# Moving the leading-part copy of the first expert's hidden activations from the Scalar engine to the Vector engine

A Trainium2 kernel in raw Bass, reviewed for correctness before it was run.

## The reference

~~~python
import numpy as np
import jax
import jax.numpy as jnp
def _softmax(x, axis=-1):
    return jax.nn.softmax(x, axis=axis)
def _gelu(x):
    return jax.nn.gelu(x, approximate=True)
def _silu(x):
    return jax.nn.silu(x)
def _sigmoid(x):
    return jax.nn.sigmoid(x)
def _layernorm(x, axis=-1, eps=1e-05):
    m = jnp.mean(x, axis=axis, keepdims=True)
    v = jnp.var(x, axis=axis, keepdims=True)
    return (x - m) / jnp.sqrt(v + eps)
def _scatter_add(tgt, idx, src, axis=0):
    return tgt.at[idx].add(src)
def _segment_sum(src, seg, n):
    return jax.ops.segment_sum(src, seg, n)
kernel_name = 'mk_flamingo_gated_d1_seqx_r8_c07e05'
def setup_inputs(seed: int=0):
    np.random.seed(seed)
    _w = jnp.asarray
    def _rec_inputs():
        import jax
        import jax.numpy as jnp
        _rk = jax.random.key(seed)
        x = 7.22e-05 + 1 * jax.random.normal(jax.random.fold_in(_rk, 1), (16, 56, 128), jnp.float32)
        _lenS = 56 - jax.random.randint(jax.random.fold_in(_rk, 7), (16,), 0, max(1, 56 // 4) + 1, jnp.int32)
        _lenS2 = 1500 - jax.random.randint(jax.random.fold_in(_rk, 8), (16,), 0, max(1, 1500 // 4) + 1, jnp.int32)
        _ctx_1024P = jax.random.normal(jax.random.fold_in(_rk, 11), (16, 16, 128), jnp.float32)
        _ctx_1024c = jax.random.dirichlet(jax.random.fold_in(_rk, 511), 0.3 * jnp.ones((16,), jnp.float32), (16, 1500))
        _ctx_1024t = jnp.einsum('bsk,bkd->bsd', _ctx_1024c, _ctx_1024P)
        _ctx_1024t = _ctx_1024t * jax.lax.rsqrt(jnp.mean(jnp.square(_ctx_1024t)) + 1e-12) * 0.953939
        ctx_1024 = 4.13588e-05 + 0.999923 * (_ctx_1024t + 0.3 * jax.random.normal(jax.random.fold_in(_rk, 611), (16, 1500, 128), jnp.float32))
        _g = jax.random.normal(jax.random.fold_in(_rk, 9001), (2, 1), jnp.float32)
        _g = jnp.sign(_g) * jnp.maximum(jnp.abs(_g), 1.0) + (_g == 0) * 1.0
        g_xattn = _g[0]
        g_ffn = _g[1]
        return (x, ctx_1024, g_xattn, g_ffn)
    x, ctx_1024, g_xattn, g_ffn = _rec_inputs()
    def _L0_xattn_setup():
        import jax, jax.numpy as jnp
        import numpy as np
        import math
        D_MODEL = 128
        NHEAD = 16
        FACTOR = 1
        B, L = (2, 512)
        def _autocorr_forward(query, key, value, Wq, bq, Wk, bk, Wv, bv, Wo, bo):
            Bq, Lq, d = query.shape
            Lk = key.shape[1]
            H = NHEAD
            Dk = d // H
            Q = (query @ Wq + bq).reshape(Bq, Lq, H, Dk).transpose(0, 2, 1, 3)
            K = (key @ Wk + bk).reshape(Bq, Lk, H, Dk).transpose(0, 2, 1, 3)
            V = (value @ Wv + bv).reshape(Bq, Lk, H, Dk).transpose(0, 2, 1, 3)
            if Lk > Lq:
                K = K[:, :, :Lq, :]
                V = V[:, :, :Lq, :]
            elif Lq > Lk:
                pad = [(0, 0), (0, 0), (0, Lq - Lk), (0, 0)]
                K = jnp.pad(K, pad)
                V = jnp.pad(V, pad)
            Lloc = Lq
            Qf = jnp.fft.rfft(Q, axis=2)
            Kf = jnp.fft.rfft(K, axis=2)
            corr = jnp.fft.irfft(Qf * jnp.conj(Kf), n=Lloc, axis=2)
            corr_mean = corr.mean(axis=-1)
            top_k = min(max(1, int(FACTOR * math.log(Lloc + 1))), Lloc)
            w, idx = jax.lax.top_k(corr_mean, top_k)
            w = jax.nn.softmax(w, axis=-1)
            ar = jnp.arange(Lloc)
            shifted = (ar[None, None, None, :] + idx[..., None]) % Lloc
            rolled = jnp.take_along_axis(V[:, :, None, :, :], shifted[..., None], axis=3)
            out = jnp.einsum('bhk,bhkld->bhld', w, rolled)
            out = out.transpose(0, 2, 1, 3).reshape(Bq, Lq, d)
            return out @ Wo + bo
        key = jax.random.key(seed)
        ks = jax.random.split(key, 12)
        s = 0.02
        inp = {'query': jax.random.normal(ks[0], (B, L, D_MODEL), dtype=jnp.float32), 'key': jax.random.normal(ks[1], (B, L, D_MODEL), dtype=jnp.float32), 'value': jax.random.normal(ks[2], (B, L, D_MODEL), dtype=jnp.float32), 'Wq': jax.random.normal(ks[3], (D_MODEL, D_MODEL), dtype=jnp.float32) * s, 'bq': jnp.zeros((D_MODEL,), dtype=jnp.float32), 'Wk': jax.random.normal(ks[4], (D_MODEL, D_MODEL), dtype=jnp.float32) * s, 'bk': jnp.zeros((D_MODEL,), dtype=jnp.float32), 'Wv': jax.random.normal(ks[5], (D_MODEL, D_MODEL), dtype=jnp.float32) * s, 'bv': jnp.zeros((D_MODEL,), dtype=jnp.float32), 'Wo': jax.random.normal(ks[6], (D_MODEL, D_MODEL), dtype=jnp.float32) * s, 'bo': jnp.zeros((D_MODEL,), dtype=jnp.float32)}
        return inp
    _L0_xattn_all = _L0_xattn_setup()
    _L0_xattn_in = {k: v for k, v in _L0_xattn_all.items() if k in ('Wq', 'bq', 'Wk', 'bk', 'Wv', 'bv', 'Wo', 'bo')}
    del _L0_xattn_all
    def _L0_ffn_setup():
        import jax, jax.numpy as jnp
        import numpy as np
        from jax import lax
        D = 128
        H = 512
        E = 8
        TOPK = 2
        key = jax.random.key(seed)
        ks = jax.random.split(key, 7)
        s = 0.02
        return {'x': jax.random.normal(ks[0], (2, 256, D), dtype=jnp.float32), 'W1': jax.random.normal(ks[1], (E, D, H), dtype=jnp.float32) * s, 'b1': jnp.zeros((E, H), dtype=jnp.float32), 'W2': jax.random.normal(ks[2], (E, H, D), dtype=jnp.float32) * s, 'b2': jnp.zeros((E, D), dtype=jnp.float32), 'Wr': jax.random.normal(ks[3], (D, E), dtype=jnp.float32) * s, 'br': jnp.zeros((E,), dtype=jnp.float32)}
    _L0_ffn_all = _L0_ffn_setup()
    _L0_ffn_in = {k: v for k, v in _L0_ffn_all.items() if k in ('W1', 'b1', 'W2', 'b2', 'Wr', 'br')}
    del _L0_ffn_all
    return {'x': x, 'ctx_1024': ctx_1024, 'g_xattn': g_xattn, 'g_ffn': g_ffn, 'L0_xattn_Wq': _L0_xattn_in['Wq'], 'L0_xattn_bq': _L0_xattn_in['bq'], 'L0_xattn_Wk': _L0_xattn_in['Wk'], 'L0_xattn_bk': _L0_xattn_in['bk'], 'L0_xattn_Wv': _L0_xattn_in['Wv'], 'L0_xattn_bv': _L0_xattn_in['bv'], 'L0_xattn_Wo': _L0_xattn_in['Wo'], 'L0_xattn_bo': _L0_xattn_in['bo'], 'L0_ffn_W1': _L0_ffn_in['W1'], 'L0_ffn_b1': _L0_ffn_in['b1'], 'L0_ffn_W2': _L0_ffn_in['W2'], 'L0_ffn_b2': _L0_ffn_in['b2'], 'L0_ffn_Wr': _L0_ffn_in['Wr'], 'L0_ffn_br': _L0_ffn_in['br']}
def reference(x, ctx_1024, g_xattn, g_ffn, L0_xattn_Wq, L0_xattn_bq, L0_xattn_Wk, L0_xattn_bk, L0_xattn_Wv, L0_xattn_bv, L0_xattn_Wo, L0_xattn_bo, L0_ffn_W1, L0_ffn_b1, L0_ffn_W2, L0_ffn_b2, L0_ffn_Wr, L0_ffn_br):
    import jax
    import jax.numpy as jnp
    def _L0_xattn_ref(query, key, value, Wq, bq, Wk, bk, Wv, bv, Wo, bo):
        import jax, jax.numpy as jnp
        import numpy as np
        import math
        D_MODEL = 128
        NHEAD = 16
        FACTOR = 1
        B, L = (2, 512)
        def _autocorr_forward(query, key, value, Wq, bq, Wk, bk, Wv, bv, Wo, bo):
            Bq, Lq, d = query.shape
            Lk = key.shape[1]
            H = NHEAD
            Dk = d // H
            Q = (query @ Wq + bq).reshape(Bq, Lq, H, Dk).transpose(0, 2, 1, 3)
            K = (key @ Wk + bk).reshape(Bq, Lk, H, Dk).transpose(0, 2, 1, 3)
            V = (value @ Wv + bv).reshape(Bq, Lk, H, Dk).transpose(0, 2, 1, 3)
            if Lk > Lq:
                K = K[:, :, :Lq, :]
                V = V[:, :, :Lq, :]
            elif Lq > Lk:
                pad = [(0, 0), (0, 0), (0, Lq - Lk), (0, 0)]
                K = jnp.pad(K, pad)
                V = jnp.pad(V, pad)
            Lloc = Lq
            Qf = jnp.fft.rfft(Q, axis=2)
            Kf = jnp.fft.rfft(K, axis=2)
            corr = jnp.fft.irfft(Qf * jnp.conj(Kf), n=Lloc, axis=2)
            corr_mean = corr.mean(axis=-1)
            top_k = min(max(1, int(FACTOR * math.log(Lloc + 1))), Lloc)
            w, idx = jax.lax.top_k(corr_mean, top_k)
            w = jax.nn.softmax(w, axis=-1)
            ar = jnp.arange(Lloc)
            shifted = (ar[None, None, None, :] + idx[..., None]) % Lloc
            rolled = jnp.take_along_axis(V[:, :, None, :, :], shifted[..., None], axis=3)
            out = jnp.einsum('bhk,bhkld->bhld', w, rolled)
            out = out.transpose(0, 2, 1, 3).reshape(Bq, Lq, d)
            return out @ Wo + bo
        return _autocorr_forward(query, key, value, Wq, bq, Wk, bk, Wv, bv, Wo, bo)
    def _L0_ffn_ref(x, W1, b1, W2, b2, Wr, br):
        import jax, jax.numpy as jnp
        import numpy as np
        from jax import lax
        D = 128
        H = 512
        E = 8
        TOPK = 2
        B, S, _ = x.shape
        xf = x.reshape(-1, D)
        logits = xf @ Wr + br
        topv, _ = lax.top_k(logits, TOPK)
        thresh = topv[:, TOPK - 1:TOPK]
        masked = jnp.where(logits >= thresh, logits, -jnp.inf)
        weights = jax.nn.softmax(masked, axis=-1)
        h = jax.nn.gelu(jnp.einsum('td,edh->eth', xf, W1) + b1[:, None, :], approximate=False)
        expert_out = jnp.einsum('eth,ehd->etd', h, W2) + b2[:, None, :]
        out = jnp.einsum('etd,te->td', expert_out, weights)
        return out.reshape(B, S, D)
    x = x + jnp.tanh(g_xattn[0]) * _L0_xattn_ref(_layernorm(x, axis=-1), ctx_1024, ctx_1024, L0_xattn_Wq, L0_xattn_bq, L0_xattn_Wk, L0_xattn_bk, L0_xattn_Wv, L0_xattn_bv, L0_xattn_Wo, L0_xattn_bo)
    x = x + jnp.tanh(g_ffn[0]) * _L0_ffn_ref(_layernorm(x, axis=-1), L0_ffn_W1, L0_ffn_b1, L0_ffn_W2, L0_ffn_b2, L0_ffn_Wr, L0_ffn_br)
    return x
_drawn_inputs = setup_inputs
def setup_inputs(seed=0):
    import zlib
    import numpy as np
    out = dict(_drawn_inputs(seed))
    spreads = {'L0_xattn_bq': (0.0, 2.0),
     'L0_xattn_bk': (0.0, 2.0),
     'L0_xattn_bv': (0.0, 0.413),
     'L0_xattn_bo': (0.0, 0.1),
     'L0_ffn_b1': (0.0, 0.498),
     'L0_ffn_b2': (0.0, 0.1),
     'L0_ffn_br': (0.0, 0.1)}
    factors = {'L0_xattn_Wq': 8.416, 'L0_xattn_Wk': 8.621}
    for name, (base, spread) in spreads.items():
        noise = np.random.default_rng([zlib.crc32(name.encode()), seed]).standard_normal(out[name].shape)
        drawn = base * np.exp(spread * noise) if base else spread * noise
        out[name] = jnp.asarray(drawn.astype(out[name].dtype))
    for name, factor in factors.items():
        out[name] = (out[name] * factor).astype(out[name].dtype)
    return out
~~~

## The kernel before

This version passed the check below.

Parts that the change does not touch are left out, as marked.

~~~python
from contextlib import ExitStack
import numpy as np
import concourse.bass as bass
from concourse import mybir
F32 = mybir.dt.float32
F32R = mybir.dt.float32r
BF16 = mybir.dt.bfloat16
ALU = mybir.AluOpType
ACT = mybir.ActivationFunctionType
AX = mybir.AxisListType
B, L, D = 16, 56, 128
NH = 16
DK = D // NH
TOP = 4
LF = L + 8 - TOP
FILL, TAKEN = 3.0e38, -3.0e38
E, H = 8, 512
ROUTES = 3
HC = H // D
RING = 3
FILL = 13
SLOTS = 3
NT = B // 2
PT = 2 * L
NF = L // 2 + 1
SP = 2 * NF
PS = 2 * SP
HT = NT // 2
HS = HT * PS
TOK = HT * PT
EPS = 1e-5
A_FWD = 0
TAB_A = A_FWD + PS
B_SUM = 0
B_INV = B_SUM + NH
B_MASK = B_INV + L
B_FWD1 = B_MASK + 2 * NH
B_IOTA = B_FWD1 + SP
B_OUT = B_IOTA + L
B_ID = B_OUT + PT
B_REP = B_ID + D
B_OWN = B_REP + D
TAB_B = B_OWN + NT
P_B2, P_B1, P_WR = 0, E, E + E * HC
PCOLS = P_WR + E
def tables():
# ... lines 47 to 67 left out
def build(nc, x, tab_ctx, w_attn, bias_rows, gates, shared_rows, cols, w_experts, tab_b, out, route_dram):
    with ExitStack() as stack:
        def sb(name, shape, dt=F32):
            return stack.enter_context(nc.sbuf_tensor(name, shape, dt))
        def sem(name):
            return stack.enter_context(nc.semaphore(name))
# ... lines 74 to 135 left out
        wel = sb("wel", [D, E, 2, H], F32R)
        hid = prod[:, :, :, :].rearrange("p k a s -> p (k a s)")[:, 0:4 * TOK].rearrange("p (s a t) -> p s a t", s=2, a=2)
        hidh = sb("hidh", [D, SLOTS, 2, TOK], F32R)
        hidl = sb("hidl", [D, SLOTS, 2, TOK], F32R)
        scaled = kf[:, :, 0, 0:TOK]
        acc = cf[:, :, 0:TOK]
        x2t = xf[:, :, 0:TOK]
        o_sb = vf[:, :, 1, 0:TOK]
        bank = stack.enter_context(nc.psum_tensor("bank", [D, 8, 512], F32))
# ... lines 145 to 170 left out
        lead_s, lead_p, we_split = sem("weights_lead_by_scalar"), sem("weights_lead_by_pool"), sem("weights_split")
        h_mm, gelu_ok, hid_hi, hid_ok = sem("hidden_products"), sem("gelu_done"), sem("hidden_lead"), sem("hidden_split")
        x2t_mm, x2t_ok, x2_in = sem("x2_turned"), sem("x2_turned_in_sbuf"), sem("x2_in_the_sum")
        y_expert, scaled_ok, acc_ok = sem("expert_products"), sem("expert_taken"), sem("experts_summed")
        sum_ok, stored = sem("sum_complete"), sem("stored")
        BY_VECTOR = (2, 3)
        LEAD_BY_SCALAR, EARLY = 2, 3
        PIECE = 128
        LAST = E * HC - 1
# ... lines 180 to 183 left out
        def normalised(i, times):
# ... lines 185 to 188 left out
            return xn_s, times * 2 * by_scalar[0] + half * by_scalar[times] + j - BY_VECTOR[times] + 1
        def unit(n, half):
            if n < HC:
                return n + 1 + HC * half
            return n + HC + 1 + (half if n == LAST else 0)
        SPLITS = [2 * (H // PIECE if e < EARLY else 1) for e in range(E)]
        def split(experts):
            return sum(SPLITS[:experts])
        BOTH = slice(0, 2)
        HALF = (slice(0, 1), slice(1, 2))
        def add_products(engine, products, out_, done):
            p = products.rearrange("p k (b s f) -> p b k s f", s=2, f=NF)
            engine.tensor_tensor(spectra(out_), p[:, :, :, 0, :], p[:, :, :, 1, :], ALU.add).then_inc(done, 1)
        block = stack.enter_context(nc.Block())
        @block.sync
        def _(sp):
            mid = TAB_A + HT * D
            sp.dma_start(x_sb[:, 0:HT, :], x[:, 0:HT, :]).then_inc(in_x[0], 16)
            sp.dma_start(ta_c[:, 0:mid], tab_ctx[:, 0:mid]).then_inc(in_c[0], 16)
            sp.dma_start(wa_sb[:, :, :], w_attn).then_inc(in_wa, 16)
            sp.dma_start(tb[:, :], tab_b).then_inc(in_tb, 16)
            def load_expert(e):
                if e >= RING:
                    sp.wait_ge(we_split, split(e - RING + 1))
                sp.dma_start(we_sb[:, e % RING, :, :], w_experts[e]).then_inc(in_we[e], 16)
            for e in range(RING + EARLY):
                load_expert(e)
            sp.wait_ge(route_sb, 2)
            sp.dma_start(route_dram, route_t[:, :, :]).then_inc(route_out, 16)
            sp.wait_ge(route_out, 16)
            for e in range(E):
                if e >= ROUTES:
                    sp.wait_ge(scaled_ok, 2 * (e - ROUTES + 1))
                sp.dma_start(route_b[:, e % ROUTES, :, :], route_dram[e:e + 1].broadcast_to([D, 2, TOK])).then_inc(in_route[e], 16)
                if e >= 1 and e + RING + EARLY - 1 < E:
                    load_expert(e + RING + EARLY - 1)
            for half in range(2):
                sp.wait_ge(sum_ok, half + 1)
                sp.dma_start(out[:, half, :], o_sb[:, half, :]).then_inc(stored, 16)
            sp.wait_ge(stored, 32)
        @block.gpsimd
        def _(gp):
            gp.dma_start(rows_sb[:, :, :], bias_rows).then_inc(in_rows, 16)
            gp.memset(minus_half[:, :], -0.5).then_inc(half_ok, 1)
            gp.wait_ge(half_ok, 1)
            def invert(times, half):
                tiles = slice(half * HT, (half + 1) * HT)
                gp.wait_ge(var_ok, 2 * times + half + 1)
                gp.tensor_tensor(rstd[:, tiles], var[:, tiles], minus_half[:, :], ALU.pow).then_inc(rstd_ok, 1)
            def rest(e, k):
                for at in range(0, H, PIECE):
                    gp.tensor_tensor(wel[:, e, k, at:at + PIECE], we_sb[:, e % RING, k, at:at + PIECE],
                                     weh[:, e, k, at:at + PIECE].bitcast(F32), ALU.subtract).then_inc(we_split, 1)
            def residual(half):
                tiles = slice(half * HT, (half + 1) * HT)
                gp.wait_ge(in_x[half], 16)
                gp.tensor_tensor(xres[:, tiles, :], x_sb[:, tiles, :], shared[:, 0:D].unsqueeze(1).broadcast_to([PT, HT, D]),
                                 ALU.add).then_inc(xres_ok, 1)
            invert(0, 0)
            invert(0, 1)
            gp.wait_ge(in_shared, 16)
            gp.wait_ge(tanh_ok, 1)
            gp.tensor_scalar(shared[:, 0:D], shared[:, 0:D], tanh_g[0:PT, 0:1], None, ALU.mult).then_inc(pool, 1)
            gp.wait_ge(pool, 1)
            residual(0)
            residual(1)
            gp.wait_ge(in_tb, 16)
            gp.tensor_scalar(centre[:, :], ident, 1.0 / D, None, ALU.subtract).then_inc(centre_ok, 1)
            for e in range(LEAD_BY_SCALAR):
                gp.wait_ge(in_we[e], 16)
                for k in range(2):
                    gp.wait_ge(lead_s, 2 * e + k + 1)
                    rest(e, k)
            def lead(e, k):
                gp.tensor_copy(weh[:, e, k, :], we_sb[:, e % RING, k, :]).then_inc(lead_p, 1)
                gp.wait_ge(lead_p, 2 * (e - LEAD_BY_SCALAR) + k + 1)
            for e in range(LEAD_BY_SCALAR, EARLY):
                gp.wait_ge(in_we[e], 16)
                for k in range(2):
                    lead(e, k)
                    rest(e, k)
            invert(1, 0)
            invert(1, 1)
            gp.wait_ge(route_ok, 1)
            def add_expert(e):
                for half in range(2):
                    gp.wait_ge(scaled_ok, 2 * e + half + 1)
                    gp.tensor_tensor(acc[:, half, :], acc[:, half, :], scaled[:, half, :], ALU.add).then_inc(acc_ok, 1)
                    if e == 1:
                        gp.wait_ge(x2t_ok, half + 1)
                        gp.wait_ge(acc_ok, half + 1)
                        gp.tensor_tensor(acc[:, half, :], acc[:, half, :], x2t[:, half, :], ALU.add).then_inc(x2_in, 1)
                        gp.wait_ge(x2_in, half + 1)
            for e in range(EARLY, E):
                gp.wait_ge(in_we[e], 16)
                for k in range(2):
                    lead(e, k)
                    gp.tensor_tensor(wel[:, e, k, :], we_sb[:, e % RING, k, :], weh[:, e, k, :].bitcast(F32),
                                     ALU.subtract).then_inc(we_split, 1)
                if e >= 5:
                    add_expert(e - 4)
            for e in range(E - 4, E - 1):
                add_expert(e)
        @block.scalar
        def _(act):
            act.dma_start(x_sb[:, HT:NT, :], x[:, HT:NT, :]).then_inc(in_x[1], 16)
            act.dma_start(ta_c[:, TAB_A + HT * D:], tab_ctx[:, TAB_A + HT * D:]).then_inc(in_c[1], 16)
            act.preload_act_table(ACT.Exp)
            act.dma_start(g_sb[:, :], gates.broadcast_to([D, 2])).then_inc(in_g, 16)
            act.dma_start(shared[:, :], shared_rows.broadcast_to([PT, D + E])).then_inc(in_shared, 16)
            act.dma_start(col_sb[:, :], cols).then_inc(in_cols, 16)
            def normalise(src, times, half):
                act.wait_ge(norm_ok, 2 * times + half + 1)
                if times == 1:
                    act.wait_ge(x2_ok, half + 1)
                for i in range(half * HT + BY_VECTOR[times], (half + 1) * HT):
                    act.activation(xn[:, i, :], src[:, i, :], ACT.Identity, bias=shift[:, i:i + 1],
                                   scale=rstd[:, i:i + 1]).then_inc(xn_s, 1)
            def context_spectra(half):
                act.wait_ge(c_spec, half + 1)
                act.copy(cf[:, half, :], bank[:, half, 0:HS]).then_inc(cf_ok, 1)
            def x_spectra(half):
                act.wait_ge(x_spec, half + 1)
                act.copy(xf[:, half, :], bank[:, 2 + half, 0:HS]).then_inc(xf_ok, 1)
            def take(projected, first, spectrum, negated, done, half):
                act.wait_ge(projected, half + 1)
                src, changed = bank[:, first + half, 0:HS], spectra(spectrum[:, half, 1, :])
                act.copy(spectrum[:, half, 0, :], src)
                act.copy(changed[:, :, negated, :], spectra(src)[:, :, 1 - negated, :])
                act.activation(changed[:, :, 1 - negated, :], spectra(src)[:, :, negated, :], ACT.Copy,
                               scale=-1.0).then_inc(done, 1)
            def lead(e, k):
                act.wait_ge(in_we[e], 16)
                act.copy(weh[:, e, k, :], we_sb[:, e % RING, k, :]).then_inc(lead_s, 1)
            def exponentials(t):
                act.wait_ge(ntop_ok, t + 1)
                act.activation(cexp[:, t, :], corr_sb[:, t, 0:L], ACT.Exp, bias=ntop[:, t:t + 1]).then_inc(cexp_ok, 1)
            def weights_turned(t):
                act.wait_ge(wt_mm, t + 1)
                act.copy(wtau_t[:, t, :], bank[0:L, 6 + t, 0:D]).then_inc(wt_ok, 1)
            def gated(half):
                act.wait_ge(y_mm, half + 1)
                act.activation(y_sb[:, half * HT:(half + 1) * HT, :], tiled(bank[0:PS, 4 + half, :]), ACT.Copy,
                               scale=tanh_g[0:PS, 0:1]).then_inc(y_ok, 1)
            def attended(half):
                act.wait_ge(stat_ok, NT + HT * (half + 1))
                act.copy(x2[:, half * HT:(half + 1) * HT, :], tiled(bank[0:PT, half, :])).then_inc(x2_ok, 1)
            def attended_turned(half):
                act.wait_ge(x2t_mm, half + 1)
                act.copy(x2t[:, half, :], bank[:, 4 + half, 0:TOK]).then_inc(x2t_ok, 1)
            def lead_of_tokens(half):
                act.wait_ge(xt_mm, half + 1)
                act.copy(xth[:, half, :], bank[:, 6 + half, 0:TOK]).then_inc(xth_ok, 1)
            def gelu(n, halves):
                last = halves.stop - 1
                act.wait_ge(h_mm, unit(n, last))
                if n >= 2:
                    act.wait_ge(hid_ok, unit(n - 2, last))
                act.activation(hid[:, n % 2, halves, :], bank[:, 2 * (n % 2):2 * (n % 2) + 2, 0:TOK][:, halves, :], ACT.Gelu,
                               bias=col_sb[:, P_B1 + n:P_B1 + n + 1]).then_inc(gelu_ok, 1)
            def lead_of_hidden(n, halves):
                last = halves.stop - 1
                act.wait_ge(gelu_ok, unit(n, last))
                if n >= SLOTS:
                    act.wait_ge(y_expert, unit(n - SLOTS, last))
                act.copy(hidh[:, n % SLOTS, halves, :], hid[:, n % 2, halves, :]).then_inc(hid_hi, 1)
            def chunk(n, halves):
                gelu(n, halves)
                lead_of_hidden(n, halves)
            act.wait_ge(in_g, 16)
            act.activation(tanh_g[:, :], g_sb[:, :], ACT.Tanh).then_inc(tanh_ok, 1)
            normalise(x_sb, 0, 0)
            context_spectra(0)
            context_spectra(1)
            normalise(x_sb, 0, 1)
            x_spectra(0)
            take(k_proj, 4, kf, 1, k_ok, 0)
            x_spectra(1)
            take(k_proj, 4, kf, 1, k_ok, 1)
            lead(0, 0)
            lead(0, 1)
            take(v_proj, 0, vf, 0, v_ok, 0)
            exponentials(0)
            take(v_proj, 0, vf, 0, v_ok, 1)
            weights_turned(0)
            lead(1, 0)
            exponentials(1)
            lead(1, 1)
            weights_turned(1)
            act.preload_act_table(ACT.Gelu)
            gated(0)
            attended(0)
            act.wait_ge(wrc_mm, 1)
            act.copy(wrc[:, :], bank[:, 6, 0:E]).then_inc(wrc_ok, 1)
            gated(1)
            normalise(x2, 1, 0)
            attended_turned(0)
            lead_of_tokens(0)
            attended(1)
            attended_turned(1)
            chunk(0, HALF[0])
            gelu(1, HALF[0])
            normalise(x2, 1, 1)
            lead_of_hidden(1, HALF[0])
            gelu(2, HALF[0])
            lead_of_tokens(1)
            lead_of_hidden(2, HALF[0])
            chunk(3, HALF[0])
            chunk(0, HALF[1])
            chunk(1, HALF[1])
            act.wait_ge(ldif_ok, 1)
            act.activation(ltanh[:, :, :], ldif[:, :, :], ACT.Tanh, scale=0.5).then_inc(ltanh_ok, 1)
            chunk(2, HALF[1])
            chunk(3, HALF[1])
            for n in range(HC, LAST):
                chunk(n, BOTH)
            chunk(LAST, HALF[0])
            chunk(LAST, HALF[1])
        @block.vector
        def _(ve):
            count = [0]
            def mark(instruction):
                count[0] += 1
                instruction.then_inc(dve, 1)
            def settle():
                ve.wait_ge(dve, count[0])
            def link(instruction):
                mark(instruction)
                settle()
            def moments(src, half):
                for i in range(HT):
                    ve.bn_stats(stat[:, half * HT + i, :], src[:, i, :]).then_inc(stat_ok, 1)
            def variances(times, half):
                tiles = slice(half * HT, (half + 1) * HT)
                ve.wait_ge(stat_ok, NT * times + HT * (half + 1))
                for i in range(half * HT, (half + 1) * HT):
                    mark(ve.bn_aggr(mv[:, i, :], stat[:, i, :]))
                settle()
                ve.tensor_scalar(var[:, tiles], mv[:, tiles, 1], EPS, None, ALU.add).then_inc(var_ok, 1)
            def normalise(src, times, half):
                tiles = slice(half * HT, (half + 1) * HT)
                ve.wait_ge(rstd_ok, 2 * times + half + 1)
                ve.scalar_tensor_tensor(out=shift[:, tiles], in0=mv[:, tiles, 0], scalar=-1.0, in1=rstd[:, tiles],
                                        op0=ALU.mult, op1=ALU.mult).then_inc(norm_ok, 1)
                if times == 1:
                    ve.wait_ge(x2_ok, half + 1)
                    ve.wait_ge(x_spec, half + 1)
                for i in range(half * HT, half * HT + BY_VECTOR[times]):
                    ve.tensor_scalar(xn[:, i, :], src[:, i, :], mv[:, i, 0:1], rstd[:, i:i + 1],
                                     ALU.subtract, ALU.mult).then_inc(xn_v, 1)
            def multiply(a, pair, products, multiplied):
                return ve.tensor_tensor(products, a.unsqueeze(1).broadcast_to([D, 2, HS]), pair, ALU.mult).then_inc(multiplied, 1)
            def scores(half):
                ve.wait_ge(q_proj, half + 1)
                ve.wait_ge(k_ok, half + 1)
                multiply(bank[:, 6 + half, 0:HS], kf[:, half, :, :], prod[:, half, :, :], qk_mul)
                ve.wait_ge(qk_mul, half + 1)
                add_products(ve, prod[:, half, :, :], qk[:, half, :], qk_ok)
            def head_sums(half):
                ve.wait_ge(heads, half + 1)
                tiles = slice(half * HT, (half + 1) * HT)
                ve.tensor_tensor(rsb[:, tiles, :].rearrange("p i (n h) -> p i n h", n=2),
                                 bank[0:PS, 2 + half, 0:HT * NH].rearrange("p (i h) -> p i h", h=NH)
                                 .unsqueeze(2).broadcast_to([PS, HT, 2, NH]),
                                 tb[0:PS, B_MASK:B_MASK + 2 * NH].rearrange("p (n h) -> p n h", n=2)
                                 .unsqueeze(1).broadcast_to([PS, HT, 2, NH]), ALU.mult).then_inc(rsb_ok, 1)
            def shift_weights(t):
                ve.wait_ge(corr, t + 1)
                mark(ve.max(top8[:, t, :], bank[:, 4 + t, 0:L]))
                mark(ve.tensor_copy(corr_sb[:, t, 0:L], bank[:, 4 + t, 0:L]))
                settle()
                ve.tensor_scalar(ntop[:, t:t + 1], top8[:, t, 0:1], -1.0, None, ALU.mult).then_inc(ntop_ok, 1)
                link(ve.memset(top8[:, t, TOP:8], FILL))
                link(ve.match_replace(taken[:, t, :], top8[:, t, :], corr_sb[:, t, :], TAKEN))
                ve.wait_ge(cexp_ok, t + 1)
                ve.scalar_tensor_tensor(out=wraw[:, t, :], in0=taken[:, t, 0:L], scalar=TAKEN, in1=cexp[:, t, :],
                                        op0=ALU.is_equal, op1=ALU.mult).then_inc(wraw_ok, 1)
            def weight_sum(t):
                ve.wait_ge(wraw_ok, t + 1)
                link(ve.tensor_reduce(wsum[:, t:t + 1], wraw[:, t, :], AX.X, ALU.add))
                mark(ve.reciprocal(winv[:, t:t + 1], wsum[:, t:t + 1]))
            def own_columns(t):
                settle()
                ve.wait_ge(ws_mm, t + 1)
                ve.scalar_tensor_tensor(out=wown[:, t, :, :], in0=bank[:, 4 + t, 0:SP].unsqueeze(1).broadcast_to([D, NT, SP]),
                                        scalar=winv[:, t:t + 1],
                                        in1=tb[:, B_OWN:B_OWN + NT].unsqueeze(2).broadcast_to([D, NT, SP]),
                                        op0=ALU.mult, op1=ALU.mult).then_inc(wown_ok, 1)
            def weighted(half):
                ve.wait_ge(wrep, half + 1)
                ve.wait_ge(v_ok, half + 1)
                multiply(bank[:, 2 + half, 0:HS], vf[:, half, :, :], tw[:, half, :, :], of_mul)
            def output_spectra(half):
                ve.wait_ge(of_mul, half + 1)
                add_products(ve, tw[:, half, :, :], of[:, half, :], of_ok)
            def rest_of_tokens(half):
                ve.wait_ge(xth_ok, half + 1)
                ve.tensor_tensor(xtl[:, half, :], bank[:, 6 + half, 0:TOK], xth[:, half, :].bitcast(F32), ALU.subtract).then_inc(xt_ok, 1)
            def rest_of_hidden(n, halves):
                last = halves.stop - 1
                ve.wait_ge(hid_hi, unit(n, last))
                if n >= SLOTS:
                    ve.wait_ge(y_expert, unit(n - SLOTS, last))
                ve.tensor_tensor(hidl[:, n % SLOTS, halves, :], hid[:, n % 2, halves, :],
                                 hidh[:, n % SLOTS, halves, :].bitcast(F32), ALU.subtract).then_inc(hid_ok, 1)
            def logit_differences():
                ve.wait_ge(in_shared, 16)
                ve.wait_ge(logit_mm, 2)
                link(ve.tensor_tensor(logit[:, :, :].rearrange("p (h i) e -> p h i e", h=2),
                                      bank[0:PT, 4:6, 0:HT * E].rearrange("p h (i e) -> p h i e", e=E),
                                      rstd[:, :].rearrange("p (h i) -> p h i", h=2).unsqueeze(3).broadcast_to([PT, 2, HT, E]), ALU.mult))
                link(ve.tensor_tensor(logit[:, :, :], logit[:, :, :], shared[:, D:D + E].unsqueeze(1).broadcast_to([PT, NT, E]), ALU.add))
                for i in range(NT):
                    mark(ve.max(ltop[:, i, :], logit[:, i, :]))
                settle()
                ve.tensor_tensor(ldif[:, :, :], ltop[:, :, 0:1].broadcast_to([PT, NT, E]), logit[:, :, :],
                                 ALU.subtract).then_inc(ldif_ok, 1)
                mark(ve.tensor_tensor(lmask[:, :, :], logit[:, :, :], ltop[:, :, 1:2].broadcast_to([PT, NT, E]), ALU.is_ge))
            def chosen():
                ve.wait_ge(ltanh_ok, 1)
                mark(ve.tensor_scalar(lnum[:, :, :], ltanh[:, :, :], -1.0, 1.0, ALU.mult, ALU.add))
                link(ve.tensor_scalar(lden[:, :, :], ltanh[:, :, :], 1.0, None, ALU.add))
                link(ve.reciprocal(lrec[:, :, :], lden[:, :, :]))
                mark(ve.tensor_tensor(lexp[:, :, :], lnum[:, :, :], lrec[:, :, :], ALU.mult))
            def routes():
                settle()
                link(ve.tensor_tensor(lexp[:, :, :], lexp[:, :, :], lmask[:, :, :], ALU.mult))
                link(ve.tensor_reduce(lsum[:, :], lexp[:, :, :], AX.X, ALU.add))
                link(ve.reciprocal(linv[:, :], lsum[:, :]))
                ve.scalar_tensor_tensor(out=route[:, :, :], in0=lexp[:, :, :], scalar=tanh_g[0:PT, 1:2],
                                        in1=linv[:, :].unsqueeze(2).broadcast_to([PT, NT, E]),
                                        op0=ALU.mult, op1=ALU.mult).then_inc(route_ok, 1)
            def take_expert(e, half):
                ve.wait_ge(y_expert, unit(HC * e + HC - 1, half))
                if e >= 2:
                    ve.wait_ge(acc_ok, 2 * (e - 2) + half + 1)
                ve.wait_ge(in_route[e], 16)
                into = acc if e == 0 else scaled
                ve.scalar_tensor_tensor(out=into[:, half, :], in0=bank[:, 6 - 2 * (e % 2) + half, 0:TOK],
                                        scalar=col_sb[:, P_B2 + e:P_B2 + e + 1], in1=route_b[:, e % ROUTES, half, :],
                                        op0=ALU.add, op1=ALU.mult).then_inc(scaled_ok, 1)
            ve.memset(filler[:, :], 0.0).then_inc(warm_ok, 1)
            ve.memset(dc[:, :], float(L)).then_inc(dc_ok, 1)
            for t in range(2):
                ve.memset(corr_sb[:, t, L:LF], FILL)
            ve.wait_ge(in_x[0], 16)
            moments(x_sb[:, 0:HT, :], 0)
            variances(0, 0)
            ve.wait_ge(in_x[1], 16)
            moments(x_sb[:, HT:NT, :], 1)
            variances(0, 1)
            normalise(x_sb, 0, 0)
            normalise(x_sb, 0, 1)
            ve.wait_ge(in_tb, 16)
            scores(0)
            scores(1)
            head_sums(0)
            shift_weights(0)
            head_sums(1)
            weight_sum(0)
            own_columns(0)
            shift_weights(1)
            weight_sum(1)
            weighted(0)
            output_spectra(0)
            own_columns(1)
            weighted(1)
            ve.wait_ge(attn, 1)
            moments(tiled(bank[0:PT, 0, :]), 0)
            output_spectra(1)
            variances(1, 0)
            normalise(x2, 1, 0)
            ve.wait_ge(attn, 2)
            moments(tiled(bank[0:PT, 1, :]), 1)
            variances(1, 1)
            rest_of_tokens(0)
            normalise(x2, 1, 1)
            rest_of_hidden(0, HALF[0])
            logit_differences()
            rest_of_hidden(1, HALF[0])
            rest_of_tokens(1)
            rest_of_hidden(2, HALF[0])
            rest_of_hidden(3, HALF[0])
            rest_of_hidden(0, HALF[1])
            rest_of_hidden(1, HALF[1])
            chosen()
            rest_of_hidden(2, HALF[1])
            routes()
            rest_of_hidden(3, HALF[1])
            for half in range(2):
                ve.wait_ge(route_mm, half + 1)
                ve.tensor_copy(route_t[:, half, :], bank[0:E, 4 + half, 0:TOK]).then_inc(route_sb, 1)
            takes = {HC * (e + 1) + 1 + half: [(e, half)] for e in range(1, E - 2) for half in range(2)}
            takes.update({2 * HC - 1: [(0, 0)], 2 * HC: [(0, 1)], HC * (E - 1) + 1: [(E - 2, 0), (E - 2, 1)]})
            for n in range(HC, LAST):
                rest_of_hidden(n, BOTH)
                for e, half in takes.get(n, ()):
                    take_expert(e, half)
            rest_of_hidden(LAST, HALF[0])
            rest_of_hidden(LAST, HALF[1])
            for half in range(2):
                take_expert(E - 1, half)
                ve.wait_ge(scaled_ok, 2 * (E - 1) + half + 1)
                ve.wait_ge(acc_ok, 2 * (E - 2))
                ve.tensor_tensor(o_sb[:, half, :], acc[:, half, :], scaled[:, half, :], ALU.add).then_inc(sum_ok, 1)
        @block.tensor
        def _(pe):
            def keep_busy(k, into):
                for _ in range(k):
                    pe.matmul(bank[:, into, :], filler[:, 0:D], filler[:, :], start=True, stop=True)
            def open_projection(k, first, half):
                pe.matmul(spectra(bank[:, first + half, 0:HS])[:, :, 0, 0], rows_sb[:, k, :], dc[:, :],
                          start=True, stop=False, skip_group_check=True)
            def to_spectra(src, first, i):
                return pe.matmul(bank[:, first + i // HT, (i % HT) * PS:(i % HT + 1) * PS], src[:, i, :],
                                 ta[:, A_FWD:A_FWD + PS], start=(i % HT == 0), stop=(i % HT == HT - 1),
                                 skip_group_check=True)
            def context_spectra(half):
                pe.wait_ge(in_c[0], 16)
                pe.wait_ge(in_c[half], 16)
                for i in range(half * HT, (half + 1) * HT):
                    mm = to_spectra(c_sb, 0, i)
                mm.then_inc(c_spec, 1)
            def x_spectra(half):
                for i in range(half * HT, (half + 1) * HT):
                    pe.wait_ge(*normalised(i, 0))
                    mm = to_spectra(xn, 2, i)
                mm.then_inc(x_spec, 1)
            def project_spectra(k, first, src, projected, half):
                pe.matmul(bank[:, first + half, 0:HS], wa_sb[:, k, :], src[:, half, :], start=False, stop=True,
                          skip_group_check=True).then_inc(projected, 1)
            def keys(half):
                pe.wait_ge(cf_ok, half + 1)
                project_spectra(1, 4, cf, k_proj, half)
            def queries(half):
                pe.wait_ge(xf_ok, half + 1)
                project_spectra(0, 6, xf, q_proj, half)
            def values(half):
                pe.wait_ge(cf_ok, half + 1)
                open_projection(2, 0, half)
                project_spectra(2, 0, cf, v_proj, half)
            def head_sums(half):
                pe.wait_ge(qk_ok, half + 1)
                for i in range(HT):
                    mm = pe.matmul(bank[0:PS, 2 + half, i * NH:(i + 1) * NH], qk[:, half, i * PS:(i + 1) * PS],
                                   tb[:, B_SUM:B_SUM + NH], start=(i == 0), stop=(i == HT - 1), skip_group_check=True)
                mm.then_inc(heads, 1)
            def correlations(t):
                pe.wait_ge(rsb_ok, t + 1)
                for j in range(HT):
                    mm = pe.matmul(bank[32 * j:32 * j + 32, 4 + t, 0:L], rsb[:, HT * t + j, :], tb[0:PS, B_INV:B_INV + L],
                                   start=True, stop=True, skip_group_check=True, tile_position=(0, 32 * j))
                mm.then_inc(corr, 1)
            def weights_turned(t):
                pe.wait_ge(wraw_ok, t + 1)
                pe.transpose(bank[0:L, 6 + t, 0:D], wraw[:, t, :], ident).then_inc(wt_mm, 1)
            def weight_spectra(t):
                pe.wait_ge(wt_ok, t + 1)
                pe.matmul(bank[:, 4 + t, 0:SP], wtau_t[:, t, :], tb[0:L, B_FWD1:B_FWD1 + SP], start=True, stop=True).then_inc(ws_mm, 1)
            def repeated(t):
                pe.wait_ge(wown_ok, t + 1)
# ... lines 650 to 682 left out
            def tokens_turned(half):
# ... lines 684 to 687 left out
                mm.then_inc(xt_mm, 1)
            def hidden(n, halves):
                e, c, slot, last = n // HC, n % HC, n % 2, halves.stop - 1
                if c == 0:
                    pe.wait_ge(we_split, split(e) + SPLITS[e] // 2)
                if n >= 2:
                    pe.wait_ge(gelu_ok, unit(n - 2, last))
                cols_ = slice(c * D, (c + 1) * D)
                operands = ((weh, xth), (wel, xth), (weh, xtl))
                for k, (w, t) in enumerate(operands):
                    for half in range(halves.start, halves.stop):
                        if n == 0:
                            pe.wait_ge(xt_ok if k == 2 else xth_ok, half + 1)
# ... lines 701 to 703 left out
            def turn_routes():
                pe.wait_ge(route_ok, 1)
                for i in range(NT):
                    at = (i % HT) * PT
                    mm = pe.transpose(bank[0:E, 4 + i // HT, at:at + PT], route[:, i, :], ident[0:PT, 0:PT])
                    if i % HT == HT - 1:
                        mm.then_inc(route_mm, 1)
            def project(n, halves):
                e, c, slot, last = n // HC, n % HC, n % SLOTS, halves.stop - 1
                if c == 0:
                    pe.wait_ge(we_split, split(e + 1))
# ... lines 715 to 718 left out
                w_of = lambda w: w[:, e, 1, c * D:(c + 1) * D]
                operands = ((weh, hidh), (wel, hidh), (weh, hidl))
                for k, (w, t) in enumerate(operands):
                    pe.wait_ge(hid_ok if k == 2 else hid_hi, unit(n, last))
                    for half in range(halves.start, halves.stop):
                        mm = pe.matmul(bank[:, 6 - 2 * (e % 2) + half, 0:TOK], w_of(w), t[:, slot, half, :],
                                       start=(c == 0 and k == 0), stop=(c == HC - 1 and k == 2))
                mm.then_inc(y_expert, 1)
            pe.wait_ge(warm_ok, 1)
            keep_busy(FILL, 3)
# ... lines 729 to 786 left out
            project(3, HALF[1])
            for n in range(HC, LAST):
                if n + 2 < LAST:
                    hidden(n + 2, BOTH)
# ... lines 791 to 796 left out
def kernel(**inputs):
# ... lines 798 to 805 left out
    w1 = ffn("W1").reshape(E, D, 1, H)
    w2 = ffn("W2").reshape(E, HC, D, D).transpose(0, 2, 1, 3).reshape(E, D, 1, H)
    tab_a, tab_b = tables()
    laid = {
# ... lines 810 to 814 left out
        "shared_rows": _np.concatenate([att("bo"), ffn("br")])[None],
        "cols": _np.concatenate([ffn("b2").T, ffn("b1").reshape(E * HC, D).T, ffn("Wr")], 1),
        "w_experts": _np.concatenate([w1, w2], 2),
        "tab_b": tab_b,
# ... lines 819 to 821 left out
    for name, v in laid.items():
        v = _np.ascontiguousarray(v)
        arrays[f"in_{name}"] = v
        args.append(nc.dram_tensor(f"in_{name}", v.shape, _mybir.dt.from_np(v.dtype), kind="ExternalInput").ap())
    out = nc.dram_tensor("out_0", (D, 2, TOK), _mybir.dt.float32, kind="ExternalOutput").ap()
    route = nc.dram_tensor("route_scratch", (E, 2, TOK), _mybir.dt.float32, kind="Internal").ap()
# ... lines 828 to 831 left out
~~~

## The change

The Scalar engine is the busy one while the first expert starts: it runs the Gelu of each hidden chunk and then also copies the result into `hidh`, the rounded leading part for the split-precision matmul. For the four chunks of expert 0 (`n < HC`) the change hands that copy to the Vector engine, just before Vector computes the remainder `hidl` from it. Scalar can then go from one Gelu straight to the next. From chunk `HC` on, the copy stays on Scalar as before, and `hid_hi` keeps the same count of increments.

~~~diff
--- before.py
+++ after.py
@@ -353,9 +353,10 @@
                     act.wait_ge(y_expert, unit(n - SLOTS, last))
                 act.copy(hidh[:, n % SLOTS, halves, :], hid[:, n % 2, halves, :]).then_inc(hid_hi, 1)
             def chunk(n, halves):
                 gelu(n, halves)
-                lead_of_hidden(n, halves)
+                if n >= HC:
+                    lead_of_hidden(n, halves)
             act.wait_ge(in_g, 16)
             act.activation(tanh_g[:, :], g_sb[:, :], ACT.Tanh).then_inc(tanh_ok, 1)
             normalise(x_sb, 0, 0)
             context_spectra(0)
@@ -388,12 +389,10 @@
             attended_turned(1)
             chunk(0, HALF[0])
             gelu(1, HALF[0])
             normalise(x2, 1, 1)
-            lead_of_hidden(1, HALF[0])
             gelu(2, HALF[0])
             lead_of_tokens(1)
-            lead_of_hidden(2, HALF[0])
             chunk(3, HALF[0])
             chunk(0, HALF[1])
             chunk(1, HALF[1])
             act.wait_ge(ldif_ok, 1)
@@ -485,8 +484,13 @@
                 ve.wait_ge(xth_ok, half + 1)
                 ve.tensor_tensor(xtl[:, half, :], bank[:, 6 + half, 0:TOK], xth[:, half, :].bitcast(F32), ALU.subtract).then_inc(xt_ok, 1)
             def rest_of_hidden(n, halves):
                 last = halves.stop - 1
+                if n < HC:
+                    ve.wait_ge(gelu_ok, unit(n, last))
+                    if n >= SLOTS:
+                        ve.wait_ge(y_expert, unit(n - SLOTS, last))
+                    ve.tensor_copy(hidh[:, n % SLOTS, halves, :], hid[:, n % 2, halves, :]).then_inc(hid_hi, 1)
                 ve.wait_ge(hid_hi, unit(n, last))
                 if n >= SLOTS:
                     ve.wait_ge(y_expert, unit(n - SLOTS, last))
                 ve.tensor_tensor(hidl[:, n % SLOTS, halves, :], hid[:, n % 2, halves, :],
~~~

## The check

The check is the build for the chip, then a run in the instruction-level simulator with its race detector on. The run must end, and the outputs must be finite and agree with the reference within bounds. The ways it can end:

A. it passes
B. a data race: two accesses to the same memory (SBUF, PSUM or DRAM) that nothing orders, a PSUM bank conflict among them
C. a semaphore race: a wait that different increments can meet, or an increment or clear that is not ordered with a wait and can change what the wait sees
D. deadlock or hang: instructions wait on each other for ever, whether the build finds the cycle, the simulator stops, or the run times out
E. NaN or inf turns up in an output or on the way
F. wrong values: finite, but they differ from the reference by more than the check allows
G. a read of memory that was never written or still holds another tile's data, or an access out of bounds
H. the build refuses the kernel: no space, an operand or instruction that the hardware rules do not allow, or a check of the builder such as low-precision accumulation
I. the chip stops the program with an error

## The review, before the run

**`hid_hi`, the signal that changes hands.** In the old version only Scalar incremented it. Now Vector makes the increments for `n < HC` and Scalar makes those for `n >= HC`.

By `unit`, chunks 0..3 of half 0 give 1..4 and chunks 0..3 of half 1 give 5..8. Chunk 4 with `BOTH` gives 9. Vector runs its eight copies in that order, so the total is right. The question is whether Scalar's first increment is held behind Vector's eighth.

- Vector's eighth is the copy in `rest_of_hidden(3, HALF[1])`. It is issued after `rest_of_hidden(2, HALF[1])` and after `routes()`, which is four dependent operations.
- Scalar's first is in `chunk(4, BOTH)`. `gelu(4)` waits for `h_mm >= 9` and `hid_ok >= unit(2, 1) = 7`.
- `lead_of_hidden(4)` then waits for `gelu_ok >= 9`, which is Scalar's own, and `y_expert >= unit(1, 1) = 6`.

None of these includes Vector's copy of (3, half 1).
- `hid_ok` 7 is chunk 2.
- `y_expert` 6 is `project(1, HALF[1])`.
- `h_mm` 9 is `hidden(4, BOTH)`, which needs `we_split` for expert 1 and `gelu_ok >= 7`. It must stand before `project(3, HALF[1])` in Tensor's program, because the loop that follows starts at `hidden(6)`. Its place there gives no order through that projection.
- The first Scalar wait that does cover it is `hid_ok >= 8` in `gelu(5)`, one chunk too late.

So with `hid_hi` at 7, either Vector's copy of chunk 3 or Scalar's copy of chunk 4 can raise it to 8. Waits on two engines are exposed.
- Vector's own `ve.wait_ge(hid_hi, unit(n, last))` at 8 could pass before its copy lands. The subtraction would then read stale `hidh[:, 0, 1]`.
- Tensor's `project(3, HALF[1])` at `k == 0` could read the same slot too early.

By time, Scalar needs a Gelu and a copy of 896 columns, about 0.9 µs each. Vector needs four small operations and a copy of 448 columns. Vector probably wins and the values would probably be right, but that is timing, not order. The rest of the file keeps one producer per counter (`lead_s`/`lead_p`, `xn_s`/`xn_v`).

**`hidh` slots.** Chunk 3 reuses slot 0 after `y_expert >= unit(0, half)`, and the new branch keeps that wait. Chunk 4 on Scalar reuses slot 1 after `y_expert >= 6`. Vector's earlier read of slot 1 is covered by `hid_ok >= 7`. Safe.

**`hid` slots.** Vector's copy waits for `gelu_ok` at the right unit. The next Gelu into the slot waits for `hid_ok` of chunk `n - 2`, which follows both Vector reads. Safe.

**Copy, then subtraction, on Vector.** The Trainium skill's page "VectorE: DVE Perf Modes" says that program order alone does not make a read after a write safe on that engine. The wait on `hid_hi` is there for this, and it holds for units 1 to 7. Only unit 8 can be met by another engine.

**Deadlock.** Vector already waited at these places for Gelu, through Scalar's copy, and for `y_expert`. `project` already needed `hid_ok` from the same Vector call. Scalar only loses waits, and the removed `lead_of_hidden(1)` and `(2)` calls are replaced inside `rest_of_hidden`. No new cycle.

**Dtypes and numerics.** `hidh` is F32R, and Vector already writes F32R into `hidl` and `xtl`. The remainder is taken against the value actually stored in `hidh`, so the split stays consistent. No new space, shape or unwritten read.

**Least trusted place:** the hand-over of `hid_hi` from Vector's unit 8 to Scalar's unit 9.

Chances: A 10%, B 8%, C 77%, D 2%, E 0.5%, F 1%, G 0.5%, H 1%, I 0%.

Forecast: C.

## The result

The version failed with a semaphore race.

~~~text
SemaphoreRace: DVE (I-700) waits for semaphore $185 hidden_lead >= 8, which can be met by DVE (I-698) (incremented it to 8) and also by Activation (I-324) (incremented it to 9): on hardware the wait may pass after either.
~~~

## The repair

A later version passed the same check. Against the failing version:

~~~diff
--- before.py
+++ after.py
@@ -164,18 +164,19 @@
         y_mm, y_ok, attn, x2_ok = sem("y_products"), sem("y_in_sbuf"), sem("attention_out"), sem("x2_ready")
         tanh_ok, xres_ok = sem("gates_ready"), sem("residual_with_bias")
         xt_mm, xth_ok, xt_ok = sem("x2_transposed"), sem("x2_lead"), sem("x2_split")
         centre_ok, wrc_mm, wrc_ok = sem("centring_matrix_ready"), sem("router_centred"), sem("router_centred_in_sbuf")
         logit_mm, ldif_ok, ltanh_ok = sem("logits"), sem("logit_differences"), sem("logit_tanh")
         route_ok, route_mm, route_sb, route_out = sem("routes"), sem("routes_transposed"), sem("routes_in_sbuf"), sem("routes_in_dram")
         in_route = [sem(f"route_weights_{e}") for e in range(E)]
         lead_s, lead_p, we_split = sem("weights_lead_by_scalar"), sem("weights_lead_by_pool"), sem("weights_split")
         h_mm, gelu_ok, hid_hi, hid_ok = sem("hidden_products"), sem("gelu_done"), sem("hidden_lead"), sem("hidden_split")
+        hid_hi_v = sem("hidden_lead_by_vector")
         x2t_mm, x2t_ok, x2_in = sem("x2_turned"), sem("x2_turned_in_sbuf"), sem("x2_in_the_sum")
         y_expert, scaled_ok, acc_ok = sem("expert_products"), sem("expert_taken"), sem("experts_summed")
         sum_ok, stored = sem("sum_complete"), sem("stored")
         BY_VECTOR = (2, 3)
         LEAD_BY_SCALAR, EARLY = 2, 3
         PIECE = 128
         LAST = E * HC - 1
         def spectra(t):
             return t.rearrange("p (b s f) -> p b s f", s=2, f=NF)
@@ -483,20 +484,22 @@
             def rest_of_tokens(half):
                 ve.wait_ge(xth_ok, half + 1)
                 ve.tensor_tensor(xtl[:, half, :], bank[:, 6 + half, 0:TOK], xth[:, half, :].bitcast(F32), ALU.subtract).then_inc(xt_ok, 1)
             def rest_of_hidden(n, halves):
                 last = halves.stop - 1
                 if n < HC:
                     ve.wait_ge(gelu_ok, unit(n, last))
                     if n >= SLOTS:
                         ve.wait_ge(y_expert, unit(n - SLOTS, last))
-                    ve.tensor_copy(hidh[:, n % SLOTS, halves, :], hid[:, n % 2, halves, :]).then_inc(hid_hi, 1)
-                ve.wait_ge(hid_hi, unit(n, last))
+                    ve.tensor_copy(hidh[:, n % SLOTS, halves, :], hid[:, n % 2, halves, :]).then_inc(hid_hi_v, 1)
+                    ve.wait_ge(hid_hi_v, unit(n, last))
+                else:
+                    ve.wait_ge(hid_hi, unit(n, last) - 2 * HC)
                 if n >= SLOTS:
                     ve.wait_ge(y_expert, unit(n - SLOTS, last))
                 ve.tensor_tensor(hidl[:, n % SLOTS, halves, :], hid[:, n % 2, halves, :],
                                  hidh[:, n % SLOTS, halves, :].bitcast(F32), ALU.subtract).then_inc(hid_ok, 1)
             def logit_differences():
                 ve.wait_ge(in_shared, 16)
                 ve.wait_ge(logit_mm, 2)
                 link(ve.tensor_tensor(logit[:, :, :].rearrange("p (h i) e -> p h i e", h=2),
                                       bank[0:PT, 4:6, 0:HT * E].rearrange("p h (i e) -> p h i e", e=E),
@@ -717,19 +720,24 @@
                 if c == 0:
                     pe.wait_ge(we_split, split(e + 1))
                     if e == 1:
                         pe.wait_ge(route_sb, 2)
                     if e >= 2:
                         pe.wait_ge(scaled_ok, 2 * (e - 1))
                 w_of = lambda w: w[:, e, 1, c * D:(c + 1) * D]
                 operands = ((weh, hidh), (wel, hidh), (weh, hidl))
                 for k, (w, t) in enumerate(operands):
-                    pe.wait_ge(hid_ok if k == 2 else hid_hi, unit(n, last))
+                    if k == 2:
+                        pe.wait_ge(hid_ok, unit(n, last))
+                    elif n < HC:
+                        pe.wait_ge(hid_hi_v, unit(n, last))
+                    else:
+                        pe.wait_ge(hid_hi, unit(n, last) - 2 * HC)
                     for half in range(halves.start, halves.stop):
                         mm = pe.matmul(bank[:, 6 - 2 * (e % 2) + half, 0:TOK], w_of(w), t[:, slot, half, :],
                                        start=(c == 0 and k == 0), stop=(c == HC - 1 and k == 2))
                 mm.then_inc(y_expert, 1)
             pe.wait_ge(warm_ok, 1)
             keep_busy(FILL, 3)
             context_spectra(0)
             context_spectra(1)
             pe.wait_ge(dc_ok, 1)
~~~

## Which parts matter

Each of these was run through the same check:

- only the part of the repair at lines 173 to 173 (from `x2t_mm, x2t_ok, x2_in = sem("x2_turned"), sem("x2_turned_in_sbuf"), se`) of the failing version: failed with a semaphore race, as before
- the repair without its part at lines 492 to 493 (from `ve.tensor_copy(hidh[:, n % SLOTS, halves, :], hid[:, n % 2, halves, :]`) of the failing version: deadlocked ("DeadlockException: Deadlock detected! / simulate(): machine quiescent with 15 timeline(s) still parked — deadlock: /   core 0 I-1027: parked on DeviceAcquire { device: Engine { engine: PE, component: WAIT_STAGE }, role: OTHER, parts: DeviceParts { mask: 65535, mode: 0 } }")
- the repair without its part at lines 726 to 726 (from `pe.wait_ge(hid_ok if k == 2 else hid_hi, unit(n, last))`) of the failing version: deadlocked ("DeadlockException: Deadlock detected! / simulate(): machine quiescent with 15 timeline(s) still parked — deadlock: /   core 0 I-1027: parked on DeviceAcquire { device: Engine { engine: PE, component: WAIT_STAGE }, role: OTHER, parts: DeviceParts { mask: 65535, mode: 0 } }")

## Why

`hid_hi` got a second producer, and the hand-over between the two producers is unordered. The changed `rest_of_hidden` makes Vector increment it for `n < HC`. `chunk` with `if n >= HC:` leaves the increments from chunk 4 on to Scalar. The total is unchanged, so every wait value still looks right.

**The arithmetic.** `unit(3, 1)` is 3 + 1 + 4 = 8, and no other chunk and half give 8. The reported wait of 8 on DVE is therefore the one in `rest_of_hidden(3, HALF[1])`. The increment to 8 on DVE is the copy just before it. `unit(4, 1)` is 9, so the Activation increment to 9 is the copy of `chunk(4, BOTH)`.

**What Scalar waits for in `chunk(4, BOTH)` before that copy.**
- `h_mm >= 9`: `hidden(4, BOTH)` stands before `project(3, HALF[1])` in Tensor's program, because that projection directly precedes a loop whose first call is `hidden(6, BOTH)`.
- `hid_ok >= unit(2, 1)` = 7.
- `gelu_ok >= 9`, Scalar's own.
- `y_expert >= unit(1, 1)` = 6.

None of these needs Vector's eighth copy, and Scalar's earlier waits ask for no more than `hid_ok` 6. The wait that would, `hid_ok >= 8`, comes only in `gelu(5)`. With the counter at 7, either increment can bring it to 8, which is what the tool states.

**Only 8 is exposed.** Scalar's first increment needs `hid_ok >= 7`, which follows Vector's seventh copy, so waits up to 7 belong to Vector. Scalar's second needs `hid_ok >= 8`, so 9 cannot be reached as 7 + 2. Tensor's `project(3, HALF[1])` waits for the same 8 and is open to the same error. The message does not name it.

**The repair.** It gives Vector its own counter, `hid_hi_v`, and leaves `hid_hi` to Scalar. The values on `hid_hi` drop by `2 * HC` = 8, so chunk 4 waits for 1. Chunks 4 to 30 give 27 increments and the two halves of `LAST` give 2 more. The final wait is 37 − 8 = 29, which matches. Each counter now has one producer in program order, so `hid_hi_v >= 8` can only mean the eighth copy. This is a cure, not a silencing.

The runs show that the parts belong together:
- **Declaration alone:** the same race, since nothing uses the new semaphore.
- **Without the Vector lines 492 to 493:** Tensor's `project` for `n < HC` waits on `hid_hi_v`, and no instruction increments it. It waits for ever.
- **Without the Tensor line 726:** `project(0, HALF[0])` comes first in Tensor's projections and waits for `hid_hi >= 1`. The only producer left is Scalar, whose first increment is at chunk 4, after all its Gelu calls of expert 0. That copy waits for `y_expert >= 6`, which is `project(1, HALF[1])`, later in Tensor's stream. Tensor waits for Scalar and Scalar for Tensor.

Both deadlock messages name a PE instruction, which fits, but they do not name the semaphore. No line of the repair is unrelated to the fault. Moving the copy to Vector is kept, so the move itself was not at fault.

**Not settled.** Lines 492 and 493 were not run apart. Holding Scalar's copy of chunk 4 behind `hid_ok >= 8` should also order the hand-over, at some cost in time (not run). No run shows wrong values: in the reported run Vector reached 8 first.

## On a chip

It could do harm: if Scalar's copy of chunk 4 finished first, the subtraction could read `hidh` before Vector's copy had landed, and Tensor could multiply what chunk 0 left in that slot. The Trainium skill's page "VectorE: DVE Perf Modes" reports stale same-engine reads when no semaphore separates two operations. Whether Scalar would ever get that far ahead is not shown; the reported run had Vector first.

## The review in hindsight

The review was right about the letter, the semaphore and the exact value. The deciding step was to ask, after finding the total correct, "whether Scalar's first increment is held behind Vector's eighth", and then to list the waits of `chunk(4, BOTH)` in front of that increment with their numbers. That gave `hid_ok` 7 and `y_expert` 6, with `hid_ok >= 8` "one chunk too late".

It also settled the place of `hidden(4, BOTH)` from the visible start of the loop, although much of Tensor's program is left out. It kept likely timing apart from order: "Vector probably wins" agrees with the message, where DVE made 8 and Activation made 9.

"Only unit 8 can be met by another engine" is correct. The reason for unit 7 is left unstated there, but the review's own `hid_ok >= 7` supplies it.

## What to carry to other kernels

When work that increments a semaphore moves to another engine for only some trips, an unchanged total does not show that each wait is met by the increment meant for it. At each hand-over, find the last increment of the engine that goes first and the first increment of the engine that takes over, and look for a wait that puts the second after the completion of the first. If there is none, one cure is to give each engine its own counter, and then to move every producer and every waiter together: here, leaving either side on the old counter deadlocked.
